# A change to a kernel

A Trainium2 kernel in raw Bass. Each change is traced through the code before it is run; then its result is given, and at the end why.

## The inputs

The reference program's inputs, by name, type and shape:

~~~text
x: float32 [128, 128, 256]
adj: float32 [128, 128]
L0_gnn_b: float32 [128]
L1_gnn_w_qkv: float32 [256, 768]
L1_gnn_w_proj: float32 [256, 256]
L1_gnn_b_proj: float32 [256]
L1_gnn_ln_gamma: float32 [256]
L1_gnn_ln_beta: float32 [256]
~~~

## The kernel

This version passes the check below. Parts that the changes do not touch are left out, as marked.

~~~python
from contextlib import ExitStack
import numpy as np
import concourse.bass as bass
from concourse import mybir
B, N, D = 128, 128, 256
H, HD = 8, 32
G = 4
STEPS = B // G
P = 128
DC = D // P
HC = P // HD
UNITS = G * DC
STACK = 3 * HD
ROWS = STACK + 2
WS = 16.0
MS = 32.0
MASKED = -1e30
SCALE = float(HD) ** -0.5 / (WS * WS)
EPS = 1e-5
SC_SLOTS = 3
SUM_SEL = 2.0 ** -8
ROW_SEL = 2.0 ** -8
OS = WS * ROW_SEL / SUM_SEL
P_SLOTS = 4
PAIRS = 4 * DC * G * N
DMAS = 3 * HC
ACT_CONST = 4
DVE_CONST = 14 + 2 * HC
def build(nc, x, adj, bias0, w_qkv, w_proj, b_proj, gamma, beta, out):
    F32, F16, BF16 = mybir.dt.float32, mybir.dt.float16, mybir.dt.bfloat16
    ALU, ACT, AX = mybir.AluOpType, mybir.ActivationFunctionType, mybir.AxisListType
    with ExitStack() as ctx:
        def sb(name, shape, dt=F32):
            return ctx.enter_context(nc.sbuf_tensor(name, shape, dt))
        def ps(name, shape, dt=F32):
            return ctx.enter_context(nc.psum_tensor(name, shape, dt))
        def sem(name):
            return ctx.enter_context(nc.semaphore(name))
# ... lines 39 to 41 left out
        gamma_sb = sb("gamma_sb", [P, D])
        beta_sb = sb("beta_sb", [P, D])
# ... lines 44 to 66 left out
        dve_cell = sb("dve_cell", [P, 2])
        pool_cell = sb("pool_cell", [P, 4])
        x_sb = sb("x_sb", [P, 2, G, D])
        y_sb = sb("y_sb", [P, 2, G, D])
        st1 = sb("st1", [P, G, 6])
        mv1 = sb("mv1", [P, G, 2])
        negm1 = sb("negm1", [P, G])
        ve1 = sb("ve1", [P, G])
        rstd1 = sb("rstd1", [P, G])
        z_sb = sb("z_sb", [P, G, D])
        h_hi = sb("h_hi", [P, G, D], F16)
        h_lo = sb("h_lo", [P, G, D], F16)
        hT = sb("hT", [P, 2, DC, G, N], F16)
        amax = sb("amax", [P, G])
        l0 = sb("l0", [P, 2, G])
        v_sb = sb("v_sb", [P, 2, G, D])
        pairs = sb("pairs", [P, 2, DC, 2, G * N], F16)
        stack = sb("stack", [P, 2, 2, H, G, N], F16)
        smax = sb("smax", [P, H, G])
# ... lines 86 to 94 left out
        o_sb = sb("o_sb", [P, G, D])
        st2 = sb("st2", [P, G, 6])
        mv2 = sb("mv2", [P, G, 2])
        ve2 = sb("ve2", [P, G])
        rstd2 = sb("rstd2", [P, G])
        t_sb = sb("t_sb", [P, G, D])
        sc_ps = [ps(f"sc_ps{i}", [P, HC, N]) for i in range(SC_SLOTS)]
        a_ps = [ps(f"a_ps{i}", [P, G * N]) for i in range(2)]
        sum_ps = ps("sum_ps", [P, 4, N])
# ... lines 104 to 112 left out
        stats1 = sem("stats1")
        mv1_ready = sem("mv1_ready")
        norm1 = sem("norm1")
        z_ready = sem("z_ready")
        hhi_ready = sem("hhi_ready")
        hlo_ready = sem("hlo_ready")
        hT_psum = sem("hT_psum")
        hT_ready = sem("hT_ready")
        a_psum = sem("a_psum")
        amax_ready = sem("amax_ready")
        l0_ready = sem("l0_ready")
        v_psum = sem("v_psum")
        v_ready = sem("v_ready")
        qk_psum = sem("qk_psum")
        qkhi_ready = sem("qkhi_ready")
# ... lines 128 to 147 left out
        o_ready = sem("o_ready")
        stats2 = sem("stats2")
        mv2_ready = sem("mv2_ready")
        norm2 = sem("norm2")
        y_init = sem("y_init")
        y_beta = sem("y_beta")
        y_o = sem("y_o")
        tg_ready = sem("tg_ready")
        y_ready = sem("y_ready")
        stored = sem("stored")
        pool_zero = sem("pool_zero")
        ms_rows = sem("ms_rows")
        xg = x.rearrange("(g b) n d -> g n b d", b=G)
        og = out.rearrange("(g b) n d -> g n b d", b=G)
        def wait(eng, s, value):
            if not isinstance(value, int) or value > 0:
                eng.wait_ge(s, value)
        def pipeline(eng, step):
            step(0, 0, True, False, False, True)
            step(1, 1, True, True, False, True)
            with eng.Fori(2, STEPS - 2, 2) as t:
                step(t, 0, True, True, True, True)
                step(t + 1, 1, True, True, True, True)
            step(STEPS - 2, 0, True, True, True, True)
            step(STEPS - 1, 1, True, True, True, False)
            step(STEPS, 0, False, True, True, False)
            step(STEPS + 1, 1, False, False, True, False)
        block = ctx.enter_context(nc.Block())
        @block.sync
        def _(sp):
            nc.sync.dma_start(x_sb[:, 0], xg[0]).then_inc(x_loaded, 16)
            nc.sync.dma_start(adj_sb[:], adj).then_inc(core_load, 16)
            nc.sync.dma_start(w_sb[:], w_qkv.rearrange("(c p) n -> p c n", p=P)).then_inc(core_load, 16)
            nc.sync.dma_start(wp_sb[:], w_proj.rearrange("(c p) n -> p c n", p=P)).then_inc(c_load, 16)
            nc.sync.dma_start(bias0_sb[:], bias0.rearrange("(p o) -> p o", o=1)).then_inc(c_load, 16)
            for vec, dst in ((gamma, gamma_sb), (beta, beta_sb), (b_proj, bproj_sb)):
                nc.sync.dma_start(dst[:], vec.rearrange("(o d) -> o d", o=1).to_broadcast([P, D])).then_inc(c_load, 16)
            def step(t, par, a, bc, d, prep):
                if bc:
                    for part, done in enumerate((chi_ready, clo_ready)):
                        sp.wait_ge(done, t)
                        row = stack[STACK + part:STACK + part + 1, 1 - par, 0].rearrange("p h b n -> p (h b) n")
                        nc.sync.dma_start(row, crow[:, part]).then_inc(crow_in, 16)
                if a:
                    for j in range(DC):
                        if j == 0:
                            wait(sp, st_psum, UNITS * (t - 1))
                        both = sp.snap(4 * t + 2 * j + 2) if not isinstance(t, int) else 4 * t + 2 * j + 2
                        wait(sp, qkhi_ready, both)
                        wait(sp, qklo_ready, both)
                        for i in range(HC):
                            head = slice(HD * i, HD * (i + 1))
                            high = bass.AP(pairs[:].tensor, HD * i * PAIRS + 2 * j * G * N,
                                           [[PAIRS, HD], [(2 * DC + 1) * G * N, 2], [1, G * N]])
                            for blk, src in enumerate((high, pairs[head, 0, j], pairs[head, 1, j])):
                                dst = stack[blk * HD:(blk + 1) * HD, par, :, HC * j + i]
                                nc.sync.dma_start(dst.rearrange("p s b n -> p s (b n)"), src).then_inc(stacked[j], 16)
            pipeline(sp, step)
        @block.tensor
        def _(pe):
# ... lines 208 to 213 left out
            def transpose_h(t, b):
                pe.wait_ge(hhi_ready, 4 * t + b + 1)
                pe.wait_ge(hlo_ready, 4 * t + b + 1)
                if b < 2:
                    wait(pe, v_ready, 2 * t - 1 + b)
                else:
                    pe.wait_ge(hT_ready, 4 * t + b - 1)
                to = a_ps[b % 2][:].bitcast(F16)
                for i, (h, c) in enumerate(((h_hi, 0), (h_hi, 1), (h_lo, 0), (h_lo, 1))):
                    mm = nc.tensor.transpose(to[:, i * N:(i + 1) * N], h[:, b, c * P:(c + 1) * P], ident16[:])
                mm.then_inc(hT_psum, 1)
            def layer0(t, i):
                pe.wait_ge(qkhi_ready, 4 * t + i + 1)
                pe.wait_ge(qklo_ready, 4 * t + i + 1)
                for k, (w, h) in enumerate(((adjT_hi, h_hi), (adjT_hi, h_lo), (adjT_lo, h_hi))):
                    mm = nc.tensor.matmul(a_ps[i][:], w[:], h[:, 2 * i:2 * i + 2].rearrange("p b d -> p (b d)"),
                                          start=(k == 0), stop=(k == 2))
                mm.then_inc(a_psum, 1)
            def project_qk(t, c):
                if c == 0:
# ... lines 234 to 245 left out
            def project_v(t, i):
                pe.wait_ge(qkhi_ready, 4 * t + 3 + i)
                pe.wait_ge(qklo_ready, 4 * t + 3 + i)
                for bb in range(2):
                    k = 0
                    for part, w in ((0, w_hi), (1, w_hi), (0, w_lo)):
                        for dc in range(DC):
                            mm = nc.tensor.matmul(a_ps[i][:, bb * D:(bb + 1) * D], hT[:, part, dc, 2 * i + bb],
                                                  w[:, dc, 2 * D:3 * D], start=(k == 0), stop=(k == 5))
                            k += 1
                mm.then_inc(v_psum, 1)
# ... lines 257 to 272 left out
            def transpose_max(g):
                pe.wait_ge(smax_ready, UNITS * (g + 1))
                wait(pe, rsum_ready, g)
                nc.tensor.transpose(sum_ps[0:H * G, 1, :], smax[:].rearrange("p h b -> p (h b)"),
                                    identf[:]).then_inc(maxT_psum, 1)
# ... lines 278 to 312 left out
            def spread(g, b):
                if b == 0:
                    pe.wait_ge(rpair_ready, g + 1)
                    pe.wait_ge(pv_ready, G * (g + 1))
                else:
                    pe.wait_ge(oT_ready, G * g + b)
                for j in range(DC):
                    mm = nc.tensor.matmul(pv_ps[:, j], sel_row[:, b * DC + j].rearrange("p h d -> p (h d)"), rpair[:],
                                          start=True, stop=True)
                mm.then_inc(r_psum, 1)
            def project_o(g, b):
                pe.wait_ge(ohi_ready, G * g + b + 1)
                pe.wait_ge(olo_ready, G * g + b + 1)
                wait(pe, o_ready, G * g + b)
                nc.tensor.matmul(o_ps[:, 0], bias_ones[:], bp_rows[:], start=True, stop=False)
                for k, (o, w) in enumerate(((oT_hi, wp_hi), (oT_hi, wp_lo), (oT_lo, wp_hi))):
                    for j in range(DC):
                        mm = nc.tensor.matmul(o_ps[:, 0], o[:, b, j], w[:, j], start=False, stop=(k == 2 and j == DC - 1))
                mm.then_inc(o_psum, 1)
            ORDER = ("S0 T0 S1 T1 T2 T3 S2 R0 S3 R1 S4 S5 R2 O0 S6 O1 R3 S7 Q0 O2 M0 Q1 O3 "
                     "L0 L1 E0 E1 E2 Q2 P0 P1 Q3 E3 P2 E4 P3 E5 V0 E6 P4 V1 P5 E7 P6 P7").split()
            def step(t, par, a, bc, d, prep):
                if isinstance(t, int) and t == 1:
                    pe.wait_ge(pool_const, 7)
                    pe.wait_ge(act_const, ACT_CONST)
                    pe.wait_ge(dve_const, DVE_CONST)
                    pe.wait_ge(ms_rows, 2)
                for what in ORDER:
                    kind, i = what[0], int(what[1])
                    if kind == "T" and a:
                        transpose_h(t, i)
                    elif kind == "L" and a:
                        layer0(t, i)
                    elif kind == "Q" and a:
                        project_qk(t, i)
                    elif kind == "V" and a:
                        project_v(t, i)
                    elif kind == "S" and bc:
                        scores(t - 1, 1 - par, i)
                    elif kind == "M" and bc:
                        transpose_max(t - 1)
                    elif kind == "E" and bc:
                        scores_T(t - 1, 1 - par, i)
                    elif kind == "P" and bc:
                        values(t - 1, 1 - par, i)
                    elif kind == "R" and d:
                        spread(t - 2, i)
                    elif kind == "O" and d:
                        project_o(t - 2, i)
            pipeline(pe, step)
        @block.scalar
        def _(act):
            act.wait_ge(adjT_ps, 1)
            nc.scalar.activation(adjT_hi[:], sc_ps[0][:, 0, :], ACT.Copy, scale=WS).then_inc(act_const, 1)
            act.wait_ge(core_load, 16 * 2)
            nc.scalar.activation(w_hi[:], w_sb[:], ACT.Copy, scale=WS).then_inc(act_const, 1)
            def later_constants():
                act.wait_ge(c_load, 16 * 5)
                nc.scalar.activation(wp_hi[:], wp_sb[:], ACT.Copy, scale=WS).then_inc(act_const, 1)
                nc.scalar.activation(bp_parts[:, 0], bproj_sb[:], ACT.Copy).then_inc(act_const, 1)
            def h_high(t, b):
                act.wait_ge(z_ready, G * t + b + 1)
                if b == 0:
                    wait(act, a_psum, 2 * t)
                    wait(act, hT_psum, G * t)
                nc.scalar.activation(h_hi[:, b], z_sb[:, b], ACT.Relu).then_inc(hhi_ready, 1)
            def take_hT(t, b):
                act.wait_ge(hT_psum, G * t + b + 1)
                if b == 0:
                    wait(act, v_psum, 2 * t)
                nc.scalar.activation(hT[:, :, :, b, :],
                                     a_ps[b % 2][:].bitcast(F16)[:, 0:4 * N].rearrange("p (s c n) -> p s c n", s=2, c=DC),
                                     ACT.Copy).then_inc(hT_ready, 1)
            def layer0_numbers(t, par):
                act.wait_ge(amax_ready, 2 * (t + 1))
                nc.scalar.activation(l0[:, par], amax[:], ACT.Relu, bias=bias0_sb[:, 0:1],
                                     scale=1.0 / WS).then_inc(l0_ready, 1)
            def start_y(g, par, b):
                if b == 0:
                    act.wait_ge(l0_ready, g + 1)
                    wait(act, stored, 16 * (g - 1))
                nc.scalar.activation(y_sb[:, par, b], x_sb[:, par, b], ACT.Identity,
                                     bias=l0[:, par, b:b + 1]).then_inc(y_init, 1)
            def load_x(t, par):
                wait(act, y_init, G * (t - 1))
                nc.scalar.dma_start(x_sb[:, par], xg[t]).then_inc(x_loaded, 16)
            def take_v(t, par, i):
                act.wait_ge(v_psum, 2 * t + i + 1)
                nc.scalar.activation(v_sb[:, par, 2 * i:2 * i + 2].rearrange("p b d -> p (b d)"), a_ps[i][:],
                                     ACT.Copy).then_inc(v_ready, 1)
            def qk_high(t, c):
                act.wait_ge(qk_psum, 4 * t + c + 1)
                if c % 2 == 0:
                    wait(act, stacked[c // 2], 16 * DMAS * t)
                nc.scalar.activation(pairs[:, c % 2, c // 2, c % 2], a_ps[c % 2][:], ACT.Copy).then_inc(qkhi_ready, 1)
            def max_high(g):
                act.wait_ge(maxT_psum, g + 1)
                wait(act, crow_in, 32 * g)
                nc.scalar.activation(crow[:, 0], sum_ps[0:H * G, 1, :], ACT.Copy, scale=-1.0 / MS).then_inc(chi_ready, 1)
            def exps(g, u):
                act.wait_ge(st_psum, UNITS * g + u + 1)
                wait(act, pv_psum, UNITS * g + u - P_SLOTS + 1)
                nc.scalar.activation(p_sb[:, u % P_SLOTS], sc_ps[(UNITS + u) % SC_SLOTS][:], ACT.Exp,
                                     scale=SCALE).then_inc(p_ready, 1)
            def take_pv(g, b):
                act.wait_ge(pv_psum, UNITS * g + DC * (b + 1))
                if b == 0:
                    wait(act, oT_ready, G * g)
                nc.scalar.activation(pv_sb[:, b], pv_ps[:, 0:DC], ACT.Copy).then_inc(pv_ready, 1)
            def o_high(g, b):
                act.wait_ge(oT_ready, G * g + b + 1)
                if b == 0:
                    wait(act, o_psum, G * g)
                nc.scalar.activation(oT_hi[:, b], oT[:, b], ACT.Copy).then_inc(ohi_ready, 1)
            def take_o(g, b):
                act.wait_ge(o_psum, G * g + b + 1)
                if b == 0:
                    wait(act, y_o, G * g)
                    wait(act, tg_ready, G * g)
                nc.scalar.activation(o_sb[:, b], o_ps[:, 0], ACT.Copy, scale=1.0 / (OS * WS)).then_inc(o_ready, 1)
            ORDER = ("T0 T1 C0 C1 O0 C2 T2 T3 O1 Y0 C3 Q0 O2 M0 Y1 Q1 Y2 Y3 X0 E0 L0 "
                     "E1 E2 Q2 A0 O3 Q3 E3 H0 E4 A1 H1 H2 E5 E6 V0 A2 H3 E7 A3 V1").split()
            def step(t, par, a, bc, d, prep):
                for what in ORDER:
                    kind, i = what[0], int(what[1])
                    if kind == "Y" and bc:
                        start_y(t - 1, 1 - par, i)
                    elif kind == "T" and a:
                        take_hT(t, i)
                        if isinstance(t, int) and t == 0 and i == G - 1:
                            later_constants()
                            load_x(1, 1)
                    elif kind == "L" and a:
                        layer0_numbers(t, par)
                    elif kind == "Q" and a:
                        qk_high(t, i)
                    elif kind == "V" and a:
                        take_v(t, par, i)
                    elif kind == "M" and bc:
                        max_high(t - 1)
                    elif kind == "E" and bc:
                        exps(t - 1, i)
                    elif kind == "A" and bc:
                        take_pv(t - 1, i)
                    elif kind == "O" and d:
                        take_o(t - 2, i)
                    elif kind == "C" and d:
                        o_high(t - 2, i)
                    elif kind == "X" and prep and not (isinstance(t, int) and t == 0):
                        load_x(t + 1, 1 - par)
                    elif kind == "H" and prep:
                        h_high(t + 1, i)
            for b in range(G):
                h_high(0, b)
            pipeline(act, step)
        @block.vector
        def _(dve):
            nc.vector.memset(mhalf[:], -0.5).then_inc(dve_const, 1)
            def stats_x(t, par):
                dve.wait_ge(x_loaded, 16 * (t + 1))
                wait(dve, mv1_ready, G * t)
                for b in range(G):
                    nc.vector.bn_stats(st1[:, b], x_sb[:, par, b]).then_inc(stats1, 1)
            def aggregate_x(t):
                dve.wait_ge(stats1, G * (t + 1))
                wait(dve, norm1, 3 * t)
                nc.vector.memset(dve_cell[:, 0:1], 0.0)
                for b in range(G):
                    nc.vector.bn_aggr(mv1[:, b], st1[:, b]).then_inc(mv1_ready, 1)
            def h_low(t, b):
                dve.wait_ge(hhi_ready, G * t + b + 1)
                if b == 0:
                    wait(dve, a_psum, 2 * t)
                nc.vector.scalar_tensor_tensor(h_lo[:, b], z_sb[:, b], 0.0, h_hi[:, b], ALU.max,
                                               ALU.subtract).then_inc(hlo_ready, 1)
            def layer0_max(t, i):
                dve.wait_ge(a_psum, 2 * t + i + 1)
                if i == 0:
                    wait(dve, l0_ready, t)
                nc.vector.tensor_reduce(amax[:, 2 * i:2 * i + 2], a_ps[i][:].rearrange("p (b d) -> p b d", b=2), AX.X,
                                        ALU.max).then_inc(amax_ready, 1)
            def qk_low(t, c):
                dve.wait_ge(qkhi_ready, 4 * t + c + 1)
                if c % 2 == 0:
                    wait(dve, stacked[c // 2], 16 * DMAS * t)
                nc.vector.tensor_tensor(pairs[:, 1 - c % 2, c // 2, c % 2], a_ps[c % 2][:], pairs[:, c % 2, c // 2, c % 2],
                                        ALU.subtract).then_inc(qklo_ready, 1)
            def row_max(g, u):
                j, b = u // G, u % G
                dve.wait_ge(s_psum, UNITS * g + u + 1)
                if u == 0:
                    wait(dve, maxT_psum, g)
                nc.vector.tensor_reduce(smax[:, HC * j:HC * (j + 1), b], sc_ps[u % SC_SLOTS][:], AX.X,
                                        ALU.max).then_inc(smax_ready, 1)
            def max_low(g):
                dve.wait_ge(chi_ready, g + 1)
                wait(dve, crow_in, 32 * g)
                nc.vector.scalar_tensor_tensor(crow[:, 1], sum_ps[0:H * G, 1, :], -1.0 / MS, crow[:, 0], ALU.mult,
                                               ALU.subtract).then_inc(clo_ready, 1)
            def invert_sums(g, part):
                if part == 0:
                    dve.wait_ge(pv_psum, UNITS * (g + 1))
                    nc.vector.reciprocal(rsum[:], sum_ps[:, 0, :]).then_inc(rsum_ready, 1)
                elif part == 1:
                    dve.wait_ge(rsum_ready, g + 1)
                    nc.vector.tensor_copy(rsum16[:], rsum[:]).then_inc(rsum16_ready, 1)
                else:
                    dve.wait_ge(rsum16_ready, g + 1)
                    wait(dve, r_psum, G * g)
                    nc.vector.scalar_tensor_tensor(rpair[:], rsum16[:], lo_rows[:, 0:1], rsum[:], ALU.mult,
                                                   ALU.add).then_inc(rpair_ready, 1)
            def scale_o(g, b):
                dve.wait_ge(r_psum, G * g + b + 1)
                dve.wait_ge(pv_ready, G * g + b + 1)
                if b == 0:
                    wait(dve, ohi_ready, G * g)
                    wait(dve, olo_ready, G * g)
                nc.vector.tensor_tensor(oT[:, b], pv_ps[:, 0:DC], pv_sb[:, b], ALU.mult).then_inc(oT_ready, 1)
            def stats_o(g, b):
                dve.wait_ge(o_ready, G * g + b + 1)
                nc.vector.bn_stats(st2[:, b], o_sb[:, b]).then_inc(stats2, 1)
            def aggregate_o(g):
                dve.wait_ge(stats2, G * (g + 1))
                wait(dve, norm2, 2 * g)
                wait(dve, tg_ready, G * g)
                nc.vector.memset(dve_cell[:, 1:2], 0.0)
                for b in range(G):
                    nc.vector.bn_aggr(mv2[:, b], st2[:, b]).then_inc(mv2_ready, 1)
            def finish(g, par, i):
                if i == 0:
                    dve.wait_ge(mv2_ready, G * (g + 1))
                    wait(dve, y_ready, G * g)
                if i == 1:
                    dve.wait_ge(norm2, 2 * (g + 1))
                for b in (i // 2 * 2, i // 2 * 2 + 1):
                    if i % 2 == 0:
                        nc.vector.scalar_tensor_tensor(t_sb[:, b], o_sb[:, b], mv2[:, b, 0:1], gamma_sb[:],
                                                       ALU.subtract, ALU.mult).then_inc(tg_ready, 1)
                    else:
                        dve.wait_ge(tg_ready, G * g + b + 1)
                        dve.wait_ge(y_o, G * g + b + 1)
                        nc.vector.scalar_tensor_tensor(y_sb[:, par, b], t_sb[:, b], rstd2[:, b:b + 1],
                                                       y_sb[:, par, b], ALU.mult, ALU.add).then_inc(y_ready, 1)
            ORDER = ("I0 I1 S0 I2 S1 O0 S2 O1 S3 S4 O2 S5 S6 B0 O3 S7 M0 Q0 Q1 "
                     "L0 L1 X0 X1 Q2 Q3 B1 B2 B3 G0 H0 H1 H2 F0 F1 F2 H3 F3").split()
            def step(t, par, a, bc, d, prep):
                for what in ORDER:
                    kind, i = what[0], int(what[1])
                    if kind == "I" and d:
                        invert_sums(t - 2, i)
                    elif kind == "O" and d:
                        scale_o(t - 2, i)
                    elif kind == "B" and d:
                        stats_o(t - 2, i)
                    elif kind == "G" and d:
                        aggregate_o(t - 2)
                    elif kind == "F" and d:
                        finish(t - 2, par, i)
                    elif kind == "S" and bc:
                        row_max(t - 1, i)
                    elif kind == "M" and bc:
                        max_low(t - 1)
                    elif kind == "L" and a:
                        layer0_max(t, i)
                    elif kind == "Q" and a:
                        qk_low(t, i)
                    elif kind == "X" and prep:
                        if i == 0:
                            stats_x(t + 1, 1 - par)
                        else:
                            aggregate_x(t + 1)
                    elif kind == "H" and prep:
                        h_low(t + 1, i)
            def split_core():
                dve.wait_ge(adjT_ps, 1)
                dve.wait_ge(act_const, 1)
                nc.vector.scalar_tensor_tensor(adjT_lo[:], sc_ps[0][:, 0, :], WS, adjT_hi[:], ALU.mult,
                                               ALU.subtract).then_inc(dve_const, 1)
                dve.wait_ge(core_load, 16 * 2)
                dve.wait_ge(act_const, 2)
                nc.vector.scalar_tensor_tensor(w_lo[:], w_sb[:], WS, w_hi[:], ALU.mult,
                                               ALU.subtract).then_inc(dve_const, 1)
            def later_constants():
                nc.vector.memset(bias_ones[:], OS * WS).then_inc(dve_const, 1)
                nc.vector.memset(bp_rows[:], 0.0).then_inc(dve_const, 1)
                for i in range(HC):
                    nc.vector.tensor_scalar(mask_q[:, i], adj_sb[:], 0.0, MASKED, ALU.is_equal,
                                            ALU.mult).then_inc(dve_const, 1)
                for i in range(HC):
                    nc.vector.tensor_scalar(mask_k[:, i], sc_ps[0][:, 0, :], 0.0, MASKED, ALU.is_equal,
                                            ALU.mult).then_inc(dve_const, 1)
                dve.wait_ge(c_load, 16 * 5)
                dve.wait_ge(act_const, 3)
                nc.vector.scalar_tensor_tensor(wp_lo[:], wp_sb[:], WS, wp_hi[:], ALU.mult,
                                               ALU.subtract).then_inc(dve_const, 1)
                dve.wait_ge(pool_const, 7)
                nc.vector.tensor_reduce(lo_rows[:], lo_pick[:].rearrange("p h u -> p (h u)"), AX.X,
                                        ALU.add).then_inc(dve_const, 1)
                dve.wait_ge(act_const, 4)
                nc.vector.tensor_tensor(bproj_r1[:], bproj_sb[:], bp_parts[:, 0], ALU.subtract).then_inc(dve_const, 1)
                dve.wait_ge(dve_const, DVE_CONST - 6)
                nc.vector.tensor_copy(bp_parts[:, 1], bproj_r1[:]).then_inc(dve_const, 1)
                dve.wait_ge(dve_const, DVE_CONST - 5)
                nc.vector.tensor_tensor(bproj_r2[:], bproj_r1[:], bp_parts[:, 1], ALU.subtract).then_inc(dve_const, 1)
                dve.wait_ge(dve_const, DVE_CONST - 4)
                nc.vector.tensor_copy(bp_parts[:, 2], bproj_r2[:]).then_inc(dve_const, 1)
                dve.wait_ge(dve_const, DVE_CONST - 3)
                for i in range(3):
                    nc.vector.tensor_copy(bp_rows[HD * i:HD * i + 1], bp_parts[HD * i:HD * i + 1, i]).then_inc(dve_const, 1)
            stats_x(0, 0)
            aggregate_x(0)
            split_core()
            for b in range(G):
                h_low(0, b)
            later_constants()
            pipeline(dve, step)
        @block.gpsimd
        def _(pool):
            for i, m in enumerate((identf, ident16, identb)):
                nc.gpsimd.memset(m[:], 0.0).then_inc(pool_zero, 1)
                pool.wait_ge(pool_zero, i + 1)
                nc.gpsimd.affine_select(out=m[:], in_=m[:], compare_op=ALU.not_equal, fill=1.0, base=0,
                                        pattern=[[-1, P]], channel_multiplier=1).then_inc(pool_const, 1)
            def carry_waits(cell):
                nc.gpsimd.tensor_tensor(pool_cell[:, cell:cell + 1], pool_cell[:, 0:1], pool_cell[:, 0:1], ALU.add)
            def invert_std_x(t):
                pool.wait_ge(mv1_ready, G * (t + 1))
                wait(pool, z_ready, G * t)
                carry_waits(1)
                nc.gpsimd.tensor_scalar(negm1[:], mv1[:, :, 0], -1.0, 0.0, ALU.mult, ALU.add).then_inc(norm1, 1)
                nc.gpsimd.tensor_scalar(ve1[:], mv1[:, :, 1], 1.0, EPS, ALU.mult, ALU.add).then_inc(norm1, 1)
                pool.wait_ge(norm1, 3 * t + 2)
                nc.gpsimd.tensor_tensor(rstd1[:], ve1[:], mhalf[:], ALU.pow).then_inc(norm1, 1)
            def normalise_x(t, par, b):
                if b == 0:
                    pool.wait_ge(norm1, 3 * t + 3)
                    wait(pool, hhi_ready, G * t)
                    wait(pool, hlo_ready, G * t)
                    carry_waits(2)
                nc.gpsimd.tensor_scalar(z_sb[:, b], x_sb[:, par, b], negm1[:, b:b + 1], rstd1[:, b:b + 1],
                                        ALU.add, ALU.mult).then_inc(z_ready, 1)
            def o_low(g, b):
                pool.wait_ge(ohi_ready, G * g + b + 1)
                if b == 0:
                    wait(pool, o_psum, G * g)
                nc.gpsimd.tensor_tensor(oT_lo[:, b], oT[:, b], oT_hi[:, b], ALU.subtract).then_inc(olo_ready, 1)
            def add_beta(g, par, b):
                if b == 0:
                    pool.wait_ge(y_init, G * (g + 1))
                nc.gpsimd.tensor_tensor(y_sb[:, par, b], y_sb[:, par, b], beta_sb[:], ALU.add).then_inc(y_beta, 1)
            def add_o(g, par, b):
                pool.wait_ge(o_ready, G * g + b + 1)
                if b == 0:
                    pool.wait_ge(y_beta, G * (g + 1))
                nc.gpsimd.tensor_tensor(y_sb[:, par, b], y_sb[:, par, b], o_sb[:, b], ALU.add).then_inc(y_o, 1)
            def normalise_o(g):
                pool.wait_ge(mv2_ready, G * (g + 1))
                wait(pool, y_ready, G * g)
                carry_waits(3)
                nc.gpsimd.tensor_scalar(ve2[:], mv2[:, :, 1], 1.0, EPS, ALU.mult, ALU.add).then_inc(norm2, 1)
                pool.wait_ge(norm2, 2 * g + 1)
                nc.gpsimd.tensor_tensor(rstd2[:], ve2[:], mhalf[:], ALU.pow).then_inc(norm2, 1)
            def store(g, par):
                pool.wait_ge(y_ready, G * (g + 1))
                nc.gpsimd.dma_start(og[g], y_sb[:, par]).then_inc(stored, 16)
            ORDER = ("C0 C1 Y0 C2 C3 B0 Y1 B1 Y2 B2 "
                     "X0 Z0 B3 Z1 Z2 Y3 N0 Z3 D0").split()
            def step(t, par, a, bc, d, prep):
                for what in ORDER:
                    kind, i = what[0], int(what[1])
                    if kind == "C" and d:
                        o_low(t - 2, i)
                    elif kind == "Y" and d:
                        add_o(t - 2, par, i)
                    elif kind == "B" and bc:
                        add_beta(t - 1, 1 - par, i)
                    elif kind == "X" and prep:
                        invert_std_x(t + 1)
                    elif kind == "Z" and prep:
                        normalise_x(t + 1, 1 - par, i)
                    elif kind == "N" and d:
                        normalise_o(t - 2)
                    elif kind == "D" and d:
                        store(t - 2, par)
            def later_constants():
                nc.gpsimd.memset(sel_sum[:], 0.0).then_inc(pool_zero, 1)
                nc.gpsimd.memset(sel_row[:], 0.0).then_inc(pool_zero, 1)
                nc.gpsimd.memset(lo_pick[:], 0.0).then_inc(pool_zero, 1)
                pool.wait_ge(pool_zero, 7)
                v = sel_sum[:].rearrange("p u (r e) -> p u r e", e=UNITS)
                nc.gpsimd.affine_select(out=v, in_=v, compare_op=ALU.not_equal, fill=SUM_SEL, base=0,
                                        pattern=[[1, UNITS], [0, HD // UNITS], [-1, UNITS]],
                                        channel_multiplier=0).then_inc(pool_const, 1)
                for part in range(2):
                    nc.gpsimd.affine_select(out=sel_row[:], in_=sel_row[:], compare_op=ALU.not_equal, fill=ROW_SEL,
                                            base=-UNITS * part, pattern=[[-1, UNITS], [-HD, HC], [0, HD]],
                                            channel_multiplier=1).then_inc(pool_const, 1)
                    pool.wait_ge(pool_const, 5 + part)
                nc.gpsimd.affine_select(out=lo_pick[:], in_=lo_pick[:], compare_op=ALU.not_equal, fill=-1.0, base=-UNITS,
                                        pattern=[[-HD, HC], [-1, UNITS]], channel_multiplier=1).then_inc(pool_const, 1)
                pool.wait_ge(pool_const, 7)
                for par in range(2):
                    nc.gpsimd.memset(stack[STACK:ROWS, par, 1], MS).then_inc(ms_rows, 1)
                    pool.wait_ge(ms_rows, par + 1)
            nc.gpsimd.memset(pool_cell[:], 0.0).then_inc(pool_zero, 1)
            pool.wait_ge(pool_zero, 4)
            pool.wait_ge(dve_const, 1)
            invert_std_x(0)
            for b in range(G):
                normalise_x(0, 0, b)
            later_constants()
            pool.wait_ge(c_load, 16 * 5)
            pipeline(pool, step)
            pool.wait_ge(stored, 16 * STEPS)
_INS = ["x", "adj", "L0_gnn_b", "L1_gnn_w_qkv", "L1_gnn_w_proj", "L1_gnn_b_proj", "L1_gnn_ln_gamma", "L1_gnn_ln_beta"]
def kernel(**inputs):
# ... lines 729 to 732 left out
    for name in _INS:
        a = np.ascontiguousarray(inputs[name])
        arrays[f"in_{name}"] = a
        args.append(nc.dram_tensor(f"in_{name}", a.shape, mybir.dt.from_np(a.dtype), kind="ExternalInput").ap())
    out = nc.dram_tensor("out", (B, N, D), mybir.dt.float32, kind="ExternalOutput").ap()
# ... lines 738 to 741 left out
~~~

## The check

Each version is built for the chip and then run in the instruction-level simulator with its race detector on. The run must end, and the outputs must be finite and agree with the reference within bounds. A version can fail by a data race, a semaphore race, a deadlock, NaN or inf, wrong values, a read of memory that it has not written, or a refusal by the build. The simulator fills memory that was never written with NaN and refuses most reads of bytes that still belong to an earlier tile.

## Change 1, to the kernel above

~~~diff
--- before.py
+++ after.py
@@ -67,18 +67,20 @@
         dve_cell = sb("dve_cell", [P, 2])
         pool_cell = sb("pool_cell", [P, 4])
         x_sb = sb("x_sb", [P, 2, G, D])
-        y_sb = sb("y_sb", [P, 2, G, D])
+        y_sb = sb("y_sb", [P, G, D])
         st1 = sb("st1", [P, G, 6])
         mv1 = sb("mv1", [P, G, 2])
         negm1 = sb("negm1", [P, G])
+        shift1 = sb("shift1", [P, G])
         ve1 = sb("ve1", [P, G])
         rstd1 = sb("rstd1", [P, G])
-        z_sb = sb("z_sb", [P, G, D])
+        h_sb = sb("h_sb", [P, G, D])
         h_hi = sb("h_hi", [P, G, D], F16)
         h_lo = sb("h_lo", [P, G, D], F16)
         hT = sb("hT", [P, 2, DC, G, N], F16)
         amax = sb("amax", [P, G])
         l0 = sb("l0", [P, 2, G])
+        l0_kept = sb("l0_kept", [P, G])
         v_sb = sb("v_sb", [P, 2, G, D])
         pairs = sb("pairs", [P, 2, DC, 2, G * N], F16)
         stack = sb("stack", [P, 2, 2, H, G, N], F16)
@@ -97,6 +99,8 @@
         mv2 = sb("mv2", [P, G, 2])
         ve2 = sb("ve2", [P, G])
         rstd2 = sb("rstd2", [P, G])
+        base2 = sb("base2", [P, G])
+        w2_sb = sb("w2_sb", [P, G, D])
         t_sb = sb("t_sb", [P, G, D])
         sc_ps = [ps(f"sc_ps{i}", [P, HC, N]) for i in range(SC_SLOTS)]
         a_ps = [ps(f"a_ps{i}", [P, G * N]) for i in range(2)]
@@ -113,7 +117,7 @@
         stats1 = sem("stats1")
         mv1_ready = sem("mv1_ready")
         norm1 = sem("norm1")
-        z_ready = sem("z_ready")
+        h_ready = sem("h_ready")
         hhi_ready = sem("hhi_ready")
         hlo_ready = sem("hlo_ready")
         hT_psum = sem("hT_psum")
@@ -121,6 +125,7 @@
         a_psum = sem("a_psum")
         amax_ready = sem("amax_ready")
         l0_ready = sem("l0_ready")
+        kept = sem("kept")
         v_psum = sem("v_psum")
         v_ready = sem("v_ready")
         qk_psum = sem("qk_psum")
@@ -149,10 +154,9 @@
         stats2 = sem("stats2")
         mv2_ready = sem("mv2_ready")
         norm2 = sem("norm2")
-        y_init = sem("y_init")
-        y_beta = sem("y_beta")
-        y_o = sem("y_o")
-        tg_ready = sem("tg_ready")
+        w2_ready = sem("w2_ready")
+        tw_ready = sem("tw_ready")
+        copied = sem("copied")
         y_ready = sem("y_ready")
         stored = sem("stored")
         pool_zero = sem("pool_zero")
@@ -182,7 +186,13 @@
             nc.sync.dma_start(bias0_sb[:], bias0.rearrange("(p o) -> p o", o=1)).then_inc(c_load, 16)
             for vec, dst in ((gamma, gamma_sb), (beta, beta_sb), (b_proj, bproj_sb)):
                 nc.sync.dma_start(dst[:], vec.rearrange("(o d) -> o d", o=1).to_broadcast([P, D])).then_inc(c_load, 16)
+            def copy_x(t):
+                wait(sp, copied, 16 * t)
+                nc.sync.dma_start(out.rearrange("(g b) n d -> g (b n) d", b=G)[t],
+                                  x.rearrange("(g b) n d -> g (b n) d", b=G)[t]).then_inc(copied, 16)
             def step(t, par, a, bc, d, prep):
+                if a:
+                    copy_x(t)
                 if bc:
                     for part, done in enumerate((chi_ready, clo_ready)):
                         sp.wait_ge(done, t)
@@ -370,12 +380,18 @@
                 act.wait_ge(c_load, 16 * 5)
                 nc.scalar.activation(wp_hi[:], wp_sb[:], ACT.Copy, scale=WS).then_inc(act_const, 1)
                 nc.scalar.activation(bp_parts[:, 0], bproj_sb[:], ACT.Copy).then_inc(act_const, 1)
+            def rectify(t, par, b):
+                if b == 0:
+                    act.wait_ge(norm1, 4 * (t + 1))
+                    wait(act, hlo_ready, G * t)
+                nc.scalar.activation(h_sb[:, b], x_sb[:, par, b], ACT.Relu, bias=shift1[:, b:b + 1],
+                                     scale=rstd1[:, b:b + 1]).then_inc(h_ready, 1)
             def h_high(t, b):
-                act.wait_ge(z_ready, G * t + b + 1)
+                act.wait_ge(h_ready, G * t + b + 1)
                 if b == 0:
                     wait(act, a_psum, 2 * t)
                     wait(act, hT_psum, G * t)
-                nc.scalar.activation(h_hi[:, b], z_sb[:, b], ACT.Relu).then_inc(hhi_ready, 1)
+                nc.scalar.activation(h_hi[:, b], h_sb[:, b], ACT.Copy).then_inc(hhi_ready, 1)
             def take_hT(t, b):
                 act.wait_ge(hT_psum, G * t + b + 1)
                 if b == 0:
@@ -385,16 +401,11 @@
                                      ACT.Copy).then_inc(hT_ready, 1)
             def layer0_numbers(t, par):
                 act.wait_ge(amax_ready, 2 * (t + 1))
+                wait(act, kept, t - 1)
                 nc.scalar.activation(l0[:, par], amax[:], ACT.Relu, bias=bias0_sb[:, 0:1],
                                      scale=1.0 / WS).then_inc(l0_ready, 1)
-            def start_y(g, par, b):
-                if b == 0:
-                    act.wait_ge(l0_ready, g + 1)
-                    wait(act, stored, 16 * (g - 1))
-                nc.scalar.activation(y_sb[:, par, b], x_sb[:, par, b], ACT.Identity,
-                                     bias=l0[:, par, b:b + 1]).then_inc(y_init, 1)
             def load_x(t, par):
-                wait(act, y_init, G * (t - 1))
+                wait(act, h_ready, G * (t - 1))
                 nc.scalar.dma_start(x_sb[:, par], xg[t]).then_inc(x_loaded, 16)
             def take_v(t, par, i):
                 act.wait_ge(v_psum, 2 * t + i + 1)
@@ -427,17 +438,14 @@
             def take_o(g, b):
                 act.wait_ge(o_psum, G * g + b + 1)
                 if b == 0:
-                    wait(act, y_o, G * g)
-                    wait(act, tg_ready, G * g)
+                    wait(act, tw_ready, G * g)
                 nc.scalar.activation(o_sb[:, b], o_ps[:, 0], ACT.Copy, scale=1.0 / (OS * WS)).then_inc(o_ready, 1)
-            ORDER = ("T0 T1 C0 C1 O0 C2 T2 T3 O1 Y0 C3 Q0 O2 M0 Y1 Q1 Y2 Y3 X0 E0 L0 "
-                     "E1 E2 Q2 A0 O3 Q3 E3 H0 E4 A1 H1 H2 E5 E6 V0 A2 H3 E7 A3 V1").split()
+            ORDER = ("X0 T0 T1 C0 C1 O0 C2 T2 T3 O1 C3 Q0 O2 M0 Q1 O3 E0 L0 "
+                     "R0 E1 E2 Q2 A0 R1 Q3 E3 R2 R3 E4 A1 H0 H1 E5 E6 H2 H3 V0 A2 E7 A3 V1").split()
             def step(t, par, a, bc, d, prep):
                 for what in ORDER:
                     kind, i = what[0], int(what[1])
-                    if kind == "Y" and bc:
-                        start_y(t - 1, 1 - par, i)
-                    elif kind == "T" and a:
+                    if kind == "T" and a:
                         take_hT(t, i)
                         if isinstance(t, int) and t == 0 and i == G - 1:
                             later_constants()
@@ -460,8 +468,12 @@
                         o_high(t - 2, i)
                     elif kind == "X" and prep and not (isinstance(t, int) and t == 0):
                         load_x(t + 1, 1 - par)
+                    elif kind == "R" and prep:
+                        rectify(t + 1, 1 - par, i)
                     elif kind == "H" and prep:
                         h_high(t + 1, i)
+            for b in range(G):
+                rectify(0, 0, b)
             for b in range(G):
                 h_high(0, b)
             pipeline(act, step)
@@ -475,16 +487,10 @@
                     nc.vector.bn_stats(st1[:, b], x_sb[:, par, b]).then_inc(stats1, 1)
             def aggregate_x(t):
                 dve.wait_ge(stats1, G * (t + 1))
-                wait(dve, norm1, 3 * t)
+                wait(dve, norm1, 4 * t)
                 nc.vector.memset(dve_cell[:, 0:1], 0.0)
                 for b in range(G):
                     nc.vector.bn_aggr(mv1[:, b], st1[:, b]).then_inc(mv1_ready, 1)
-            def h_low(t, b):
-                dve.wait_ge(hhi_ready, G * t + b + 1)
-                if b == 0:
-                    wait(dve, a_psum, 2 * t)
-                nc.vector.scalar_tensor_tensor(h_lo[:, b], z_sb[:, b], 0.0, h_hi[:, b], ALU.max,
-                                               ALU.subtract).then_inc(hlo_ready, 1)
             def layer0_max(t, i):
                 dve.wait_ge(a_psum, 2 * t + i + 1)
                 if i == 0:
@@ -533,28 +539,27 @@
                 nc.vector.bn_stats(st2[:, b], o_sb[:, b]).then_inc(stats2, 1)
             def aggregate_o(g):
                 dve.wait_ge(stats2, G * (g + 1))
-                wait(dve, norm2, 2 * g)
-                wait(dve, tg_ready, G * g)
+                wait(dve, norm2, 4 * g)
+                wait(dve, tw_ready, G * g)
                 nc.vector.memset(dve_cell[:, 1:2], 0.0)
                 for b in range(G):
                     nc.vector.bn_aggr(mv2[:, b], st2[:, b]).then_inc(mv2_ready, 1)
-            def finish(g, par, i):
-                if i == 0:
-                    dve.wait_ge(mv2_ready, G * (g + 1))
-                    wait(dve, y_ready, G * g)
-                if i == 1:
-                    dve.wait_ge(norm2, 2 * (g + 1))
+            def finish(g, i):
                 for b in (i // 2 * 2, i // 2 * 2 + 1):
                     if i % 2 == 0:
-                        nc.vector.scalar_tensor_tensor(t_sb[:, b], o_sb[:, b], mv2[:, b, 0:1], gamma_sb[:],
-                                                       ALU.subtract, ALU.mult).then_inc(tg_ready, 1)
+                        dve.wait_ge(w2_ready, G * g + b + 1)
+                        if b == 0:
+                            wait(dve, y_ready, G * g)
+                        nc.vector.scalar_tensor_tensor(t_sb[:, b], o_sb[:, b], mv2[:, b, 0:1], w2_sb[:, b],
+                                                       ALU.subtract, ALU.mult).then_inc(tw_ready, 1)
                     else:
-                        dve.wait_ge(tg_ready, G * g + b + 1)
-                        dve.wait_ge(y_o, G * g + b + 1)
-                        nc.vector.scalar_tensor_tensor(y_sb[:, par, b], t_sb[:, b], rstd2[:, b:b + 1],
-                                                       y_sb[:, par, b], ALU.mult, ALU.add).then_inc(y_ready, 1)
+                        dve.wait_ge(tw_ready, G * g + b + 1)
+                        if b == 0:
+                            wait(dve, stored, 16 * g)
+                        nc.vector.scalar_tensor_tensor(y_sb[:, b], t_sb[:, b], base2[:, b:b + 1], beta_sb[:],
+                                                       ALU.add, ALU.add).then_inc(y_ready, 1)
             ORDER = ("I0 I1 S0 I2 S1 O0 S2 O1 S3 S4 O2 S5 S6 B0 O3 S7 M0 Q0 Q1 "
-                     "L0 L1 X0 X1 Q2 Q3 B1 B2 B3 G0 H0 H1 H2 F0 F1 F2 H3 F3").split()
+                     "X0 X1 L0 L1 Q2 Q3 B1 B2 B3 G0 F0 F1 F2 F3").split()
             def step(t, par, a, bc, d, prep):
                 for what in ORDER:
                     kind, i = what[0], int(what[1])
@@ -567,7 +572,7 @@
                     elif kind == "G" and d:
                         aggregate_o(t - 2)
                     elif kind == "F" and d:
-                        finish(t - 2, par, i)
+                        finish(t - 2, i)
                     elif kind == "S" and bc:
                         row_max(t - 1, i)
                     elif kind == "M" and bc:
@@ -581,8 +586,6 @@
                             stats_x(t + 1, 1 - par)
                         else:
                             aggregate_x(t + 1)
-                    elif kind == "H" and prep:
-                        h_low(t + 1, i)
             def split_core():
                 dve.wait_ge(adjT_ps, 1)
                 dve.wait_ge(act_const, 1)
@@ -622,8 +625,6 @@
             stats_x(0, 0)
             aggregate_x(0)
             split_core()
-            for b in range(G):
-                h_low(0, b)
             later_constants()
             pipeline(dve, step)
         @block.gpsimd
@@ -637,63 +638,69 @@
                 nc.gpsimd.tensor_tensor(pool_cell[:, cell:cell + 1], pool_cell[:, 0:1], pool_cell[:, 0:1], ALU.add)
             def invert_std_x(t):
                 pool.wait_ge(mv1_ready, G * (t + 1))
-                wait(pool, z_ready, G * t)
+                wait(pool, h_ready, G * t)
                 carry_waits(1)
+                nc.gpsimd.tensor_scalar(ve1[:], mv1[:, :, 1], 1.0, EPS, ALU.mult, ALU.add).then_inc(norm1, 1)
                 nc.gpsimd.tensor_scalar(negm1[:], mv1[:, :, 0], -1.0, 0.0, ALU.mult, ALU.add).then_inc(norm1, 1)
-                nc.gpsimd.tensor_scalar(ve1[:], mv1[:, :, 1], 1.0, EPS, ALU.mult, ALU.add).then_inc(norm1, 1)
-                pool.wait_ge(norm1, 3 * t + 2)
+                pool.wait_ge(norm1, 4 * t + 1)
                 nc.gpsimd.tensor_tensor(rstd1[:], ve1[:], mhalf[:], ALU.pow).then_inc(norm1, 1)
-            def normalise_x(t, par, b):
-                if b == 0:
-                    pool.wait_ge(norm1, 3 * t + 3)
-                    wait(pool, hhi_ready, G * t)
-                    wait(pool, hlo_ready, G * t)
-                    carry_waits(2)
-                nc.gpsimd.tensor_scalar(z_sb[:, b], x_sb[:, par, b], negm1[:, b:b + 1], rstd1[:, b:b + 1],
-                                        ALU.add, ALU.mult).then_inc(z_ready, 1)
+                pool.wait_ge(norm1, 4 * t + 3)
+                nc.gpsimd.tensor_tensor(shift1[:], negm1[:], rstd1[:], ALU.mult).then_inc(norm1, 1)
+            def h_low(t, b):
+                pool.wait_ge(hhi_ready, G * t + b + 1)
+                if b == 0:
+                    wait(pool, a_psum, 2 * t)
+                    wait(pool, hT_psum, G * t)
+                nc.gpsimd.tensor_tensor(h_lo[:, b], h_sb[:, b], h_hi[:, b], ALU.subtract).then_inc(hlo_ready, 1)
             def o_low(g, b):
                 pool.wait_ge(ohi_ready, G * g + b + 1)
                 if b == 0:
                     wait(pool, o_psum, G * g)
                 nc.gpsimd.tensor_tensor(oT_lo[:, b], oT[:, b], oT_hi[:, b], ALU.subtract).then_inc(olo_ready, 1)
-            def add_beta(g, par, b):
-                if b == 0:
-                    pool.wait_ge(y_init, G * (g + 1))
-                nc.gpsimd.tensor_tensor(y_sb[:, par, b], y_sb[:, par, b], beta_sb[:], ALU.add).then_inc(y_beta, 1)
-            def add_o(g, par, b):
-                pool.wait_ge(o_ready, G * g + b + 1)
-                if b == 0:
-                    pool.wait_ge(y_beta, G * (g + 1))
-                nc.gpsimd.tensor_tensor(y_sb[:, par, b], y_sb[:, par, b], o_sb[:, b], ALU.add).then_inc(y_o, 1)
             def normalise_o(g):
                 pool.wait_ge(mv2_ready, G * (g + 1))
                 wait(pool, y_ready, G * g)
                 carry_waits(3)
                 nc.gpsimd.tensor_scalar(ve2[:], mv2[:, :, 1], 1.0, EPS, ALU.mult, ALU.add).then_inc(norm2, 1)
-                pool.wait_ge(norm2, 2 * g + 1)
+                nc.gpsimd.tensor_scalar(base2[:], mv2[:, :, 0], 1.0, 0.0, ALU.mult, ALU.add).then_inc(norm2, 1)
+                pool.wait_ge(norm2, 4 * g + 1)
                 nc.gpsimd.tensor_tensor(rstd2[:], ve2[:], mhalf[:], ALU.pow).then_inc(norm2, 1)
-            def store(g, par):
+                pool.wait_ge(kept, g + 1)
+                pool.wait_ge(norm2, 4 * g + 2)
+                nc.gpsimd.tensor_tensor(base2[:], base2[:], l0_kept[:], ALU.add).then_inc(norm2, 1)
+            def keep_l0(g, par):
+                pool.wait_ge(l0_ready, g + 1)
+                wait(pool, norm2, 4 * g)
+                carry_waits(1)
+                nc.gpsimd.tensor_scalar(l0_kept[:], l0[:, par], 1.0, 0.0, ALU.mult, ALU.add).then_inc(kept, 1)
+            def widen(g, b):
+                if b == 0:
+                    pool.wait_ge(norm2, 4 * (g + 1))
+                    carry_waits(2)
+                nc.gpsimd.tensor_scalar(w2_sb[:, b], gamma_sb[:], rstd2[:, b:b + 1], 1.0,
+                                        ALU.mult, ALU.add).then_inc(w2_ready, 1)
+            def store(g):
+                pool.wait_ge(copied, 16 * (g + 1))
                 pool.wait_ge(y_ready, G * (g + 1))
-                nc.gpsimd.dma_start(og[g], y_sb[:, par]).then_inc(stored, 16)
-            ORDER = ("C0 C1 Y0 C2 C3 B0 Y1 B1 Y2 B2 "
-                     "X0 Z0 B3 Z1 Z2 Y3 N0 Z3 D0").split()
+                nc.gpsimd.dma_start(og[g], y_sb[:], accum_op=ALU.add).then_inc(stored, 16)
+            ORDER = "C0 C1 C2 X0 C3 N0 K0 W0 W1 W2 W3 H0 H1 D0 H2 H3".split()
             def step(t, par, a, bc, d, prep):
                 for what in ORDER:
                     kind, i = what[0], int(what[1])
                     if kind == "C" and d:
                         o_low(t - 2, i)
-                    elif kind == "Y" and d:
-                        add_o(t - 2, par, i)
-                    elif kind == "B" and bc:
-                        add_beta(t - 1, 1 - par, i)
                     elif kind == "X" and prep:
                         invert_std_x(t + 1)
-                    elif kind == "Z" and prep:
-                        normalise_x(t + 1, 1 - par, i)
+                    elif kind == "H" and prep:
+                        h_low(t + 1, i)
                     elif kind == "N" and d:
                         normalise_o(t - 2)
+                    elif kind == "K" and bc:
+                        keep_l0(t - 1, 1 - par)
+                    elif kind == "W" and d:
+                        widen(t - 2, i)
                     elif kind == "D" and d:
-                        store(t - 2, par)
+                        store(t - 2)
             def later_constants():
                 nc.gpsimd.memset(sel_sum[:], 0.0).then_inc(pool_zero, 1)
                 nc.gpsimd.memset(sel_row[:], 0.0).then_inc(pool_zero, 1)
@@ -719,7 +726,7 @@
             pool.wait_ge(dve_const, 1)
             invert_std_x(0)
             for b in range(G):
-                normalise_x(0, 0, b)
+                h_low(0, b)
             later_constants()
             pool.wait_ge(c_load, 16 * 5)
             pipeline(pool, step)
~~~

### Trace

1. Hunks in order.
 - Buffers: `y_sb` loses its parity (8 KiB to 4 KiB a partition). `z_sb` becomes `h_sb`. `shift1`, `l0_kept`, `base2` and `w2_sb` (4 KiB) are new. Growth is tens of bytes.
 - Semaphores: `h_ready`, `kept`, `w2_ready`, `tw_ready`, `copied` are new. `z_ready`, `y_init`, `y_beta`, `y_o`, `tg_ready` go.
 - SP: `copy_x(t)` copies x to `out` in DRAM.
 - ACT: `rectify` is added, `h_high` reads `h_sb`, `start_y` goes, and `layer0_numbers`, `load_x`, `take_o` and ORDER change.
 - DVE: `h_low` goes, in the prologue too. `finish` and the `norm1`/`norm2` counts change, and X moves before L.
 - Pool: `shift1`, `h_low`, `base2`, `keep_l0`, `widen` and an accumulating `store` are added. The normalise and y additions go.

2. Arithmetic. `rectify` gives relu(x*rstd + shift), with `shift1` = negm1*rstd1, equal to the old normalise and relu. `w2_sb` = gamma*rstd+1, so `t_sb` = (o-mean)*gamma*rstd + o - mean. `base2` = mean + l0. Adding `base2` and `beta_sb` gives LN + o + l0, and x arrives through the copy. The sum matches the old one.

3. DRAM: can the accumulate meet the copy? `copy_x(0)` lifts `copied` to 16. `copy_x(1)` first waits for 16, so copies never overlap. `store(g)` waits `copied` 16*(g+1) and `y_ready` 4*(g+1). For g=0 that is 16 and 4; for g=31, 512 and 128. The Trainium skill's DMA page allows accumulation only on a DMA issued from GpSimd, which this is, and warns that other accesses to the same bytes must be kept apart by a semaphore. Groups occupy different rows, and the copy is complete. Closed by `pool.wait_ge(copied, 16 * (g + 1))`.

4. `y_sb` with one slot. `finish(g,1)` waits `stored` 16*g before overwriting it: at g=1, 16, from `store(0)` in Pool step 2, while F1 runs in DVE step 3. `y_ready` cannot reach the next group's count before that, so two stores are never in flight together. Closed.

5. `norm1` counts. `invert_std_x(t)` adds four: ve1, negm1, rstd1, shift1. The waits 4t+1 and 4t+3 cover ve1, then rstd1 with negm1. At t=0 these are 1, 3 and final 4, and `rectify(0,0,0)` waits 4. At t=5 the final is 24, and the reader waits 24. Overwriting rstd1 or shift1 waits `h_ready` 4t. `aggregate_x` waits `norm1` 4t. Closed.

6. `norm2` and `kept`. `normalise_o(g)` adds ve2, base2, rstd2, base2 again. Its wait `kept` >= g+1 sits on the Pool queue, which also raises `kept`: can it block itself? Step 2: N0 is g=0 and needs 1, and `keep_l0(0)` ran in step 1. K0 in step 2 is `keep_l0(1)`, waiting `norm2` 4, supplied by N0 just before. Step 33: N0 is g=31 and needs 32, and `keep_l0(31)` ran in step 32. `layer0_numbers(t)` waits `kept` t-1, supplied by `keep_l0(t-2)`, the reader of the same parity. Closed.

7. `x_sb` reuse. `load_x(t+1)` waits `h_ready` 4t, so `rectify(t-1)` is done. That rectify followed `norm1`, `mv1_ready` and `stats_x(t-1)`. Step 1: `load_x(2)` waits 4 and replaces x(0). `load_x(1)` completed earlier, because `rectify(1)` in ACT step 0 needed statistics from it. `x_loaded` therefore has no overlapping increments. Closed.

8. Deadlock around the new orders, step t. ACT R0 needs Pool X0, which follows C0..C2. ACT issues those before R0. X0 needs DVE X1, which sits before Q2, so DVE does not wait for ACT Q2 first. Pool N0 needs DVE G0, after Q3. ACT Q3 needs R0 and R1, fed by Pool X0 ahead of N0. W0 follows N0 and feeds F0. D0 needs F3, which needs only W and the prior store. H2 and H3 follow D0 and are wanted by PE T2 and T3 of step t+1. No cycle appears in the printed lines.

9. Buffers of the finish. `w2_sb` and `base2` are rewritten only after `y_ready` 4g. `mv2` is rewritten only after `norm2` 4g and `tw_ready` 4g. `o_sb` is rewritten after `tw_ready` 4g, and stats_o precedes finish on DVE. DVE reads `mv2` after `w2_ready`, which follows Pool's `mv2_ready` wait. `pool_cell` column 1 is now written by X0 and K0. X0's write is followed by the self-wait on `norm1` 4t+3. K0's write is followed by H, whose `hlo_ready` feeds PE, then ACT's C tasks, whose `ohi_ready` Pool waits for before the next X0. Closed.

10. `h_hi`, `h_lo` and `h_sb`. Pool `h_low(t)` waits `hhi_ready`, `a_psum` 2t and `hT_psum` 4t. `rectify(t)` waits `hlo_ready` 4t. All operands are SBUF, so the ban on GpSimd in PSUM is not touched. Closed for these bytes.

11. What else did the removed DVE `h_low` carry? In the prologue DVE ran `split_core()` and then `h_low(0, b)`. `split_core` writes `adjT_lo` and `w_lo`, raising `dve_const` to 2 and 3. The old `hlo_ready` increments followed these writes on DVE's strict FIFO queue, so `pe.wait_ge(hlo_ready, ...)` in `transpose_h(0, b)` also ordered PE after both. Does the new increment still do so?
 Pool's chain before `h_low(0)` is `dve_const` >= 1 (only `mhalf`), `mv1_ready` 4 (before `split_core`), and `hhi_ready`. ACT's chain is `adjT_ps`, `core_load`, `norm1` 4, `h_ready`. ACT never waits for `dve_const`. So none of these covers count 3.

12. Which PE reads of those bytes come first? PE step 0 runs T0..T3, Q0, Q1, L0, L1. `layer0(0,0)` reads `adjT_lo` after `qklo_ready` 1, and DVE's `qk_low(0,0)` follows `split_core`, so that read is ordered. `project_v` is ordered likewise. Q0 and Q1 run before any `qklo_ready` requirement of step 0. Their body is partly left out. `project_v` shows the split-weight product `(0, w_hi), (1, w_hi), (0, w_lo)` over columns 2*D:3*D, and `w_lo` spans the whole QKV weight.
 The printed `dve_const` wait on PE is guarded by `t == 1`, one step too late for Q0. `hT_ready` comes from ACT and does not contain `w_lo` either.

13. Timing against ordering. The write of `w_lo` starts after `act_const` 2, while ACT goes on to rectify, h_high and take_hT, so it probably finishes first. Nothing in the printed lines proves it. A race detector needs an ordering, and the Trainium skill's overview says engines synchronise only through semaphores. Left-out PE lines could hold a wait on `dve_const` ahead of Q0 of step 0; none printed does.

14. Weighing. The DRAM accumulate is the riskiest-looking access and closes with `copied`. Counts, buffer reuse and queue orders hold. The one open place is PE's first read of `w_lo` in step 0, whose ordering went through DVE's `hlo_ready` and vanished when `h_low` moved to Pool. The forecast is a data race on `w_lo` between `split_core` and the first query/key projection, with the unseen lines as the remaining doubt.

Verdict before the run: it fails with a data race (chance of passing: 36 in 100).

### Result

The version passed the check. It also gave the right result on a Trainium2 chip.

## Why change 1 passed

A near version deadlocked:

~~~text
DeadlockException: Deadlock detected!
simulate(): machine quiescent with 38 timeline(s) still parked — deadlock:
  Core 0: PL waits for DVE, DVE waits for ACT, ACT waits for PL.
  The program has branches, so an instruction said to be still to come may never run.
  Core 0: PL is stuck at I-4061 (EventSemaphore, just before kernel.py:636): mv2_ready (Sem145) is 0 and mu
~~~

From that version to this one (the hunks that bear on the fault; one other is left out):

~~~diff
--- before.py
+++ after.py
@@ -81,4 +81,5 @@
         amax = sb("amax", [P, G])
         l0 = sb("l0", [P, 2, G])
+        l0_kept = sb("l0_kept", [P, G])
         v_sb = sb("v_sb", [P, 2, G, D])
         pairs = sb("pairs", [P, 2, DC, 2, G * N], F16)
@@ -125,4 +126,5 @@
         amax_ready = sem("amax_ready")
         l0_ready = sem("l0_ready")
+        kept = sem("kept")
         v_psum = sem("v_psum")
         v_ready = sem("v_ready")
@@ -400,5 +402,5 @@
             def layer0_numbers(t, par):
                 act.wait_ge(amax_ready, 2 * (t + 1))
-                wait(act, norm2, 4 * (t - 1))
+                wait(act, kept, t - 1)
                 nc.scalar.activation(l0[:, par], amax[:], ACT.Relu, bias=bias0_sb[:, 0:1],
                                      scale=1.0 / WS).then_inc(l0_ready, 1)
@@ -664,6 +666,12 @@
                 pool.wait_ge(norm2, 4 * g + 1)
                 nc.gpsimd.tensor_tensor(rstd2[:], ve2[:], mhalf[:], ALU.pow).then_inc(norm2, 1)
+                pool.wait_ge(kept, g + 1)
                 pool.wait_ge(norm2, 4 * g + 2)
-                nc.gpsimd.tensor_tensor(base2[:], base2[:], l0[:, par], ALU.add).then_inc(norm2, 1)
+                nc.gpsimd.tensor_tensor(base2[:], base2[:], l0_kept[:], ALU.add).then_inc(norm2, 1)
+            def keep_l0(g, par):
+                pool.wait_ge(l0_ready, g + 1)
+                wait(pool, norm2, 4 * g)
+                carry_waits(1)
+                nc.gpsimd.tensor_scalar(l0_kept[:], l0[:, par], 1.0, 0.0, ALU.mult, ALU.add).then_inc(kept, 1)
             def widen(g, b):
                 if b == 0:
@@ -676,5 +684,5 @@
                 pool.wait_ge(y_ready, G * (g + 1))
                 nc.gpsimd.dma_start(og[g], y_sb[:], accum_op=ALU.add).then_inc(stored, 16)
-            ORDER = "C0 C1 C2 X0 C3 N0 W0 W1 W2 W3 H0 H1 D0 H2 H3".split()
+            ORDER = "C0 C1 C2 X0 C3 N0 K0 W0 W1 W2 W3 H0 H1 D0 H2 H3".split()
             def step(t, par, a, bc, d, prep):
                 for what in ORDER:
@@ -687,5 +695,7 @@
                         h_low(t + 1, i)
                     elif kind == "N" and d:
-                        normalise_o(t - 2, par)
+                        normalise_o(t - 2)
+                    elif kind == "K" and bc:
+                        keep_l0(t - 1, 1 - par)
                     elif kind == "W" and d:
                         widen(t - 2, i)
~~~

The riskiest place is the wait in `layer0_numbers` before it overwrites a parity of `l0`. In this version it is `wait(act, kept, t - 1)`. At t=2 it needs `kept` 1. `keep_l0(0)` supplies that in Pool step 1 from `l0_ready` 1, raised in ACT step 0. The later `wait(pool, norm2, 4 * g)` in `keep_l0` is met by N0, just before K0 on the same queue, and N0's own `pool.wait_ge(kept, g + 1)` is met by the previous step's K0.

The near version had `wait(act, norm2, 4 * (t - 1))`. At t=2 ACT L0 needs `norm2` 4, which only Pool N0 for g=0 raises. N0 waits for `mv2_ready` 4. DVE raises that in G0, behind Q2, and `qk_low(2, 2)` needs `qkhi_ready` from ACT Q2, which stands behind L0. The message gives the same ring, PL to DVE to ACT to PL, with `mv2_ready` at 0, so group 0. That ACT and DVE stand at L0 and Q2 is likely; the message names only Pool's place.

The deciding rule comes from the code: each queue follows its ORDER, and a wait holds back what stands behind it. The copy into `l0_kept` frees `l0` one step earlier.

The trace in hindsight. Steps 12 and 14, and the verdict, went wrong; step 11 is right about the printed chains, and step 13 rightly left room for a wait in the unprinted lines. Step 12 took the first query/key projection as reading `w_lo` with nothing ordering it after `split_core`, and step 14 made that the forecast. It was assumed that moving `h_low` off DVE removed the only ordering. But step 12 saw `project_qk` only as far as `if c == 0:`, so the printed lines showed no unordered read. They showed only that the old `hlo_ready` had supplied an order as well. No race was reported, so the passing version shows no such fault; which line orders the read is not shown. The chip's right result shows correct values in that run, not an ordering.

Step 6 traced `kept` through steps 1, 2, 32 and 33 correctly and closed the real risk. Step 8 walked the three queues but never named ACT L0, the place where the near version's ring closed. `wait(act, kept, t - 1)` before Q2 in ORDER, set against K0, shows it.

To carry over. When a reader moves to another engine and its semaphore guards a buffer's reuse, find in which step the awaited increment is issued, and whether its own inputs stand behind the new wait in the ORDER lists. An order lost with a removed block is a fault only once a later access that needed it is seen with nothing else that orders it.
